# A change to a kernel

A Trainium2 kernel in Tile for eight cores. Each change is traced through the code before it is run; then its result is given, and at the end why.

## The inputs

From the reference program:

~~~python
kernel_name = 'mk_seq_postln_d1_jaxref_r8_731139'
~~~

The reference program's inputs, by name, type and shape, before any split over the cores:

~~~text
L0_attn_inputs_embeds: bfloat16 [8, 256, 128]
L0_attn_Wqkv: bfloat16 [12, 384, 128]
L0_attn_bqkv: bfloat16 [12, 384]
L0_attn_Wproj: bfloat16 [12, 128, 128]
L0_attn_bproj: bfloat16 [12, 128]
L0_ffn_q_w: bfloat16 [128, 128]
L0_ffn_k_w: bfloat16 [128, 128]
L0_ffn_v_w: bfloat16 [128, 128]
L0_ffn_out_w: bfloat16 [128, 128]
L0_ffn_gate_w: bfloat16 [128, 128]
L0_ffn_gate_b: bfloat16 [128]
L0_ffn_scale_w: bfloat16 [16, 8]
L0_ffn_n1_g: bfloat16 [128]
L0_ffn_n1_b: bfloat16 [128]
L0_ffn_n2_g: bfloat16 [128]
L0_ffn_n2_b: bfloat16 [128]
L0_ffn_moe_gate_w: bfloat16 [128, 8]
L0_ffn_moe_gate_b: bfloat16 [8]
L0_ffn_w1: bfloat16 [8, 128, 256]
L0_ffn_b1: bfloat16 [8, 256]
L0_ffn_ln_g: bfloat16 [8, 256]
L0_ffn_ln_b: bfloat16 [8, 256]
L0_ffn_w2: bfloat16 [8, 256, 128]
L0_ffn_b2: bfloat16 [8, 128]
L0_ffn_res_scale: bfloat16 [8]
~~~

## The kernel

This version passes the check below.

~~~python
import ml_dtypes
import numpy as np
from concourse import mybir
BF = mybir.dt.bfloat16
F32 = mybir.dt.float32
U32 = mybir.dt.uint32
ALU = mybir.AluOpType
ACT = mybir.ActivationFunctionType
AX = mybir.AxisListType
NL = 12
NE = 7
SC = 8.0 ** -0.5
EPS = 1e-5
ENG = {mybir.EngineType.PE, mybir.EngineType.DVE, mybir.EngineType.Activation}
C_ID, C_ID2, C_BLK, C_TRI, C_IOTA, C_CM = 0, 128, 256, 384, 400, 416
C_SEL = C_CM + 512
CW = C_SEL + 256
def input_shard_spec():
    return {"L0_attn_inputs_embeds": (("core_a", "core_b", "hbm"), None, None)}
def kernel(tc, ins, outs):
    nc = tc.nc
    V, S, G, T, SP = nc.vector, nc.scalar, nc.gpsimd, nc.tensor, nc.sync
    def I(n):
        a = ins["L0_" + n]
        return a[(slice(None),) * len(a.shape)]
    x_in = I("attn_inputs_embeds")
    out = outs[0]
    with tc.sbuf_pool(name="const", bufs=1) as cp, tc.sbuf_pool(name="work", bufs=2) as wk:
        def ct(shape, dt, name):
            return cp.tile(shape, dt, name=name)
        bf = ml_dtypes.bfloat16
        cst = np.zeros((128, CW), dtype=bf)
        p = np.arange(128)
        eye = np.eye(128)
        cst[:, C_ID:C_ID + 128] = eye
        cst[:, C_ID2:C_ID2 + 128] = 2 * eye
        blk_np = (p[:, None] // 8 == p[None, :] // 8).astype(np.float32)
        cst[:, C_BLK:C_BLK + 128] = blk_np
        cst[:, C_TRI:C_TRI + NL] = p[:, None] <= np.arange(NL)[None, :]
        cst[:, C_IOTA:C_IOTA + 8] = np.arange(8)[None, :]
        for j in range(4):
            cst[:, C_CM + 128 * j:C_CM + 128 * (j + 1)] = ((p // 8) % 4 == j)[None, :]
        for i in range(2):
            cst[:, C_SEL + 128 * i:C_SEL + 128 * (i + 1)] = (p % 32 == i)[:, None]
        cst_d = nc.inline_tensor(cst, name="cst_tab")
        K = ct([128, CW], BF, "K")
        xT0 = ct([128, 256], BF, "xT0")
        WqkvT = [ct([128, 384], BF, f"WqkvT{l}") for l in range(NL)]
        WpT = ct([128, NL, 128], BF, "WpT")
        Wp = ct([128, NL, 128], BF, "Wp")
        bq = ct([128, 384], BF, "bq")
        bp = ct([128, 128], BF, "bp")
        V.memset(bq[:], 0.0)
        V.memset(bp[:], 0.0)
        wq_src = I("attn_Wqkv")
        wp_src = I("attn_Wproj")
        SP.dma_start_transpose(out=xT0[:].unsqueeze(1), in_=x_in[0])
        S.dma_start(out=K[:, 0:C_CM], in_=cst_d[:, 0:C_CM])
        S.dma_start(out=bq[:NL], in_=I("attn_bqkv"))
        S.dma_start(out=bp[:NL], in_=I("attn_bproj"))
        SP.dma_start_transpose(out=WqkvT[0][:].unsqueeze(1), in_=wq_src[0])
        SP.dma_start(out=Wp[:, 0:2], in_=wp_src[0:2].rearrange("l a b -> a l b"))
        SP.dma_start_transpose(out=WqkvT[1][:].unsqueeze(1), in_=wq_src[1])
        SP.dma_start_transpose(out=WpT[:, 0:2].rearrange("p l c -> p (l c)").unsqueeze(1), in_=wp_src[0:2].rearrange("l a b -> (l a) b"))
        SP.dma_start_transpose(out=WqkvT[2][:].unsqueeze(1), in_=wq_src[2])
        SP.dma_start_transpose(out=WqkvT[3][:].unsqueeze(1), in_=wq_src[3])
        SP.dma_start(out=Wp[:, 2:6], in_=wp_src[2:6].rearrange("l a b -> a l b"))
        SP.dma_start_transpose(out=WpT[:, 2:6].rearrange("p l c -> p (l c)").unsqueeze(1), in_=wp_src[2:6].rearrange("l a b -> (l a) b"))
        for l in range(4, 7):
            SP.dma_start_transpose(out=WqkvT[l][:].unsqueeze(1), in_=wq_src[l])
        SP.dma_start(out=Wp[:, 6:12], in_=wp_src[6:12].rearrange("l a b -> a l b"))
        SP.dma_start_transpose(out=WpT[:, 6:12].rearrange("p l c -> p (l c)").unsqueeze(1), in_=wp_src[6:12].rearrange("l a b -> (l a) b"))
        for l in range(7, 12):
            SP.dma_start_transpose(out=WqkvT[l][:].unsqueeze(1), in_=wq_src[l])
        qw = ct([128, 128], BF, "qw"); kw = ct([128, 128], BF, "kw"); vw = ct([128, 128], BF, "vw")
        ow = ct([128, 128], BF, "ow"); gw = ct([128, 128], BF, "gw")
        for t, n in ((qw, "q_w"), (kw, "k_w"), (vw, "v_w"), (ow, "out_w"), (gw, "gate_w")):
            G.dma_start(out=t[:], in_=I("ffn_" + n))
        scol = ct([128, 1], BF, "scol")
        G.dma_start(out=scol[:], in_=I("ffn_scale_w").rearrange("h (d o) -> (h d) o", o=1))
        gbcol = ct([128, 1], BF, "gbcol")
        G.dma_start(out=gbcol[:], in_=I("ffn_gate_b").rearrange("(d o) -> d o", o=1))
        G.dma_start(out=K[:, C_CM:CW], in_=cst_d[:, C_CM:CW])
        lnr = ct([128, 4, 128], BF, "lnr")
        for i, n in enumerate(("n1_g", "n1_b", "n2_g", "n2_b")):
            SP.dma_start(out=lnr[:, i], in_=I("ffn_" + n).partition_broadcast(128))
        mgw = ct([128, 8], BF, "mgw")
        SP.dma_start(out=mgw[:], in_=I("ffn_moe_gate_w"))
        mgb = ct([128, 8], BF, "mgb")
        SP.dma_start(out=mgb[:], in_=I("ffn_moe_gate_b").partition_broadcast(128))
        W1 = ct([128, NE, 256], BF, "W1")
        SP.dma_start(out=W1[:], in_=I("ffn_w1")[1:8].rearrange("e c f -> c e f"))
        W2 = ct([128, NE, 2, 128], BF, "W2")
        for fc in range(2):
            SP.dma_start(out=W2[:, :, fc], in_=I("ffn_w2")[1:8, fc * 128:(fc + 1) * 128].rearrange("e p d -> p e d"))
        tab = ct([128, 3, 256], BF, "tab")
        tab2 = ct([128, 129], BF, "tab2")
        G.memset(tab[:], 0.0)
        G.memset(tab2[:], 0.0)
        for i, n in enumerate(("b1", "ln_g", "ln_b")):
            SP.dma_start(out=tab[:8, i], in_=I("ffn_" + n))
        SP.dma_start(out=tab2[:8, 0:128], in_=I("ffn_b2"))
        SP.dma_start(out=tab2[:8, 128:129], in_=I("ffn_res_scale").rearrange("(e o) -> e o", o=1))
        ident = K[:, C_ID:C_ID + 128]
        id2 = K[:, C_ID2:C_ID2 + 128]
        blk = K[:, C_BLK:C_BLK + 128]
        tri = K[:, C_TRI:C_TRI + NL]
        sel = [K[:, C_SEL + 128 * i:C_SEL + 128 * (i + 1)] for i in range(2)]
        iota = K[:, C_IOTA:C_IOTA + 8]
        ones = ct([128, 128], BF, "ones")
        V.memset(ones[:], 1.0)
        epsc = ct([128, 1], F32, "epsc")
        V.memset(epsc[:], EPS)
        warm = ct([128, 1], F32, "warm")
        S.activation(warm[:], epsc[:], ACT.Sqrt)
        mask = ct([128, 128], F32, "mask")
        V.tensor_scalar(mask[:], blk, SC, None, op0=ALU.mult)
        va = ct([128, 2, 16, 9], BF, "va")
        G.memset(va[:, :, :, 8:9], 1.0)
        mq = [ct([128, 128], BF, f"mq{u}") for u in range(8)]
        for u in range(8):
            G.memset(mq[u][:], 0.0)
        oh = [ct([128, 128], BF, f"oh{i}") for i in range(2)]
        for i in range(2):
            G.memset(oh[i][:], 0.0)
        def ln_stats(chunks, name, mid=None):
            st = wk.tile([128, 2, 6], F32, name="st_" + name)
            mv = wk.tile([128, 2, 2], F32, name="mv_" + name)
            sd = wk.tile([128, 2], F32, name="sd_" + name)
            r = wk.tile([128, 2], F32, name="rs_" + name)
            for i in range(2):
                V.bn_stats(st[:, i], chunks[i])
            for i in range(2):
                V.bn_aggr(mv[:, i], st[:, i])
            S.activation(sd[:], mv[:, :, 1], ACT.Sqrt, bias=epsc[:, 0:1])
            if mid:
                mid(mv)
            V.reciprocal(r[:], sd[:])
            return mv, r
        h = [ct([128, 128], BF, f"h{i}") for i in range(2)]
        qcol = ct([128, NL], F32, "qcol")
        cbp = ct([128, NL], F32, "cbp")
        BDq = ct([128, 128], BF, "BDq")
        kwm = ct([128, 4, 128], BF, "kwm")
        with tc.psum_pool(name="pl", bufs=1) as pp:
            def pt(shape, tag, dt=F32, bufs=1):
                return pp.tile(shape, dt, name=tag, tag=tag, bufs=bufs)
            xv = xT0[:].rearrange("c (p j) -> c j p", j=2)
            with tc.manual_schedule(engines=ENG):
                XZ = pt([128, 512], "XZ")
                Xa = XZ[:, 0:256]
                Za = XZ[:, 256:512].rearrange("p (j c) -> p j c", j=2)
                def mmx(o, lhsT, rhs, start):
                    T.matmul(o, lhsT=lhsT, rhs=rhs, start=start, stop=True, skip_group_check=True)
                def kv_bias(l):
                    ps = [pt([128, 512], f"pkv{j}")[:, 0:256] for j in range(2)]
                    for j in range(2):
                        mmx(ps[j][:], K[:, C_ID + l:C_ID + l + 1].to_broadcast([128, 128]), bq[:, 128:384], True)
                    return ps
                def kv_x(ps, xs, l):
                    for j in range(2):
                        mmx(ps[j][:], xs[j], WqkvT[l][:, 128:384], False)
                def kv_evac(ps):
                    KV = [wk.tile([128, 256], BF, name=f"KV{j}", tag=f"KV{j}", bufs=2) for j in range(2)]
                    V.tensor_copy(KV[0][:], ps[0][:])
                    S.copy(KV[1][:], ps[1][:])
                    return KV
                def mk_P(l):
                    pP = pt([128, 384], "P")
                    mmx(pP[:], Wp[:, l], WqkvT[l + 1][:], True)
                    return pP
                pq = pt([128, 256], "pq")
                pkv = kv_bias(0)
                kv_x(pkv, [xv[:, 0], xv[:, 1]], 0)
                KV = kv_evac(pkv)
                mmx(pq[:], WqkvT[0][:, 0:128], xv, True)
                c0 = pt([128, 384], "P")
                mmx(c0[:, 0:NL], bq[:, 0:128], K[:, C_ID:C_ID + NL], True)
                mmx(c0[:, NL:2 * NL], bp[:], tri, True)
                S.copy(qcol[:], c0[:, 0:NL])
                S.copy(cbp[:], c0[:, NL:2 * NL])
                qT = wk.tile([128, 256], BF, name="qT", tag="qT", bufs=2)
                S.activation(qT[:], pq[:], ACT.Identity, bias=qcol[:, 0:1])
                mmx(Xa, ident, xv, True)
                xh = wk.tile([128, 256], BF, name="xh", tag="xh", bufs=2)
                pP = mk_P(0)
                for l in range(NL):
                    last = l == NL - 1
                    pM = pt([128, 128], "pM")
                    T.matmul(pM[:], lhsT=KV[0][:, 0:128], rhs=KV[0][:, 128:256], start=True, stop=False)
                    T.matmul(pM[:], lhsT=KV[1][:, 0:128], rhs=KV[1][:, 128:256], start=False, stop=True)
                    if l == 0:
                        for j in range(2):
                            mmx(Za[:, j], xv[:, j], id2, False)
                            mmx(Za[:, j], ones[:], bp[:], False)
                        S.activation(xh[:], Xa, ACT.Identity, bias=cbp[:, 0:1])
                    if not last:
                        P = wk.tile([128, 384], BF, name="P", tag="Ps", bufs=2)
                        V.tensor_copy(P[:], pP[:])
                        npkv = kv_bias(l + 1)
                        if l + 1 < NL - 1:
                            pP = mk_P(l + 1)
                    M = wk.tile([128, 128], BF, name="M", tag="M", bufs=2)
                    V.tensor_tensor(M[:], pM[:], mask[:], op=ALU.mult)
                    y = [wk.tile([128, 128], BF, name=f"y{j}", tag=f"y{j}", bufs=2) for j in range(2)]
                    for j in range(2):
                        py = pt([128, 128], f"py{j}")
                        mmx(py[:], M[:], qT[:, j * 128:(j + 1) * 128], True)
                        (V.tensor_copy if j == 0 else S.copy)(y[j][:], py[:])
                    if not last:
                        kv_x(npkv, [xh[:, 0:128], xh[:, 128:256]], l + 1)
                        npq = pt([128, 256], "pq")
                        mmx(npq[:], WqkvT[l + 1][:, 0:128], xh[:], True)
                        for j in range(2):
                            mmx(npkv[j][:], y[j][:], P[:, 128:384], False)
                        KV = kv_evac(npkv)
                        for j in range(2):
                            mmx(npq[:, j * 128:(j + 1) * 128], P[:, 0:128], y[j][:], False)
                        qT = wk.tile([128, 256], BF, name="qT", tag="qT", bufs=2)
                        S.activation(qT[:], npq[:], ACT.Identity, bias=qcol[:, l + 1:l + 2])
                        if l < NL - 2:
                            for j in range(2):
                                mmx(Xa[:, j * 128:(j + 1) * 128], WpT[:, l], y[j][:], False)
                    for j in range(2):
                        mmx(Za[:, j], y[j][:], WpT[:, l], False)
                    if l < NL - 2:
                        xh = wk.tile([128, 256], BF, name="xh", tag="xh", bufs=2)
                        S.activation(xh[:], Xa, ACT.Identity, bias=cbp[:, l + 1:l + 2])
                    if l == 8:
                        BD = ct([128, 128], BF, "BD")
                        sc32 = ct([128, 1], F32, "sc32")
                        G.tensor_copy(sc32[:], scol[:])
                        gbh = ct([128, 1], F32, "gbh")
                        G.tensor_scalar(gbh[:], gbcol[:], 0.5, None, op0=ALU.mult)
                        V.tensor_scalar(BD[:], blk, sc32[:, 0:1], None, op0=ALU.mult)
                        G.tensor_tensor(kwm[:], kw[:].unsqueeze(1).to_broadcast([128, 4, 128]),
                                        K[:, C_CM:C_SEL].rearrange("p (j d) -> p j d", j=4), op=ALU.mult)
                    if l == 10:
                        pqt = pt([128, 128], "P", dt=BF)
                        T.transpose(pqt[:], qw[:], ident)
                        qwT = ct([128, 128], BF, "qwT")
                        S.copy(qwT[:], pqt[:])
                        pbd = pt([128, 128], "P")
                        mmx(pbd[:], qwT[:], BD[:], True)
                        S.copy(BDq[:], pbd[:])
                pd = pt([128, 512], "pkv0")
                for _ in range(8):
                    mmx(pd[:], ident, K[:, 0:512], True)
                mv, r = ln_stats([Za[:, 0], Za[:, 1]], "l1")
                S.activation(warm[:], epsc[:], ACT.Exp)
                for i in range(2):
                    V.tensor_scalar(h[i][:], Za[:, i], mv[:, i, 0:1], r[:, i:i + 1], op0=ALU.subtract, op1=ALU.mult)
        hT = ct([128, 256], BF, "hT")
        km = [ct([128, 256], BF, f"km{j}") for j in range(4)]
        qs = ct([128, 256], BF, "qs")
        hb = ct([128, 2, 128], F32, "hb")
        x1 = [ct([128, 128], BF, f"x1{i}") for i in range(2)]
        x2 = ct([128, 2, 128], F32, "x2")
        with tc.psum_pool(name="pa", bufs=1) as pp:
            def pt(shape, tag, dt=F32, bufs=1):
                return pp.tile(shape, dt, name=tag, tag=tag, bufs=bufs)
            def mmx(o, lhsT, rhs, start=True):
                T.matmul(o, lhsT=lhsT, rhs=rhs, start=start, stop=True, skip_group_check=True)
            with tc.manual_schedule(engines=ENG):
                pot = pt([128, 512], "po")
                po = pot[:, 0:288].rearrange("p (i h d) -> p i h d", i=2, h=16)
                trr = pot[:, 288:352].bitcast(BF)
                UN = [(0, 0), (1, 0), (0, 1), (1, 1), (2, 0), (3, 0), (2, 1), (3, 1)]
                def s_tile():
                    return pt([128, 2, 256], "S", bufs=3)
                def st_tile():
                    return pt([128, 2, 2, 256], "ST", bufs=2)
                pth = [pt([128, 128], "ST", dt=BF, bufs=2) for _ in range(2)]
                for j in range(2):
                    T.transpose(pth[j][:], h[j][:], ident)
                V.tensor_copy(hT[:, 0:128], pth[0][:])
                S.copy(hT[:, 128:256], pth[1][:])
                pz, pq, pk0 = pt([128, 256], "S", bufs=3), pt([128, 256], "S", bufs=3), pt([128, 256], "S", bufs=3)
                pk13 = pt([128, 4, 256], "ST", bufs=2)
                pv = pt([128, 2, 128], "ST", bufs=2)
                mmx(pz[:], BDq[:], hT[:])
                mmx(pq[:], qw[:], hT[:])
                mmx(pk0[:], kwm[:, 0], hT[:])
                for j in range(1, 4):
                    mmx(pk13[:, j - 1], kwm[:, j], hT[:])
                for j in range(2):
                    mmx(pv[:, j], hT[:, j * 128:(j + 1) * 128], vw[:])
                th = wk.tile([128, 256], F32, name="th")
                S.activation(th[:], pz[:], ACT.Tanh, scale=0.5)
                S.activation(km[0][:], pk0[:], ACT.Copy, scale=SC)
                V.scalar_tensor_tensor(qs[:], th[:], 1.0, pq[:], op0=ALU.add, op1=ALU.mult)
                S.activation(km[1][:], pk13[:, 0], ACT.Copy, scale=SC)
                S.copy(va[:, :, :, 0:8], pv[:].rearrange("p i (h d) -> p i h d", h=16))
                for j in range(2, 4):
                    S.activation(km[j][:], pk13[:, j - 1], ACT.Copy, scale=SC)
                SB, EX, STT, EXI = {}, {}, {}, {}
                def s_ops(k):
                    j, gp = UN[k // 2]
                    g = 2 * gp + k % 2
                    SB[k] = ps = s_tile()
                    sl = slice(32 * g, 32 * g + 32)
                    return [lambda i=i: mmx(ps[:, i], qs[sl, i * 128:(i + 1) * 128], km[j][sl]) for i in range(2)]
                def s_max(k):
                    g = 2 * UN[k // 2][1] + k % 2
                    V.tensor_reduce(mq[k // 2][:, 32 * g:32 * g + 2], SB[k][:], axis=AX.X, op=ALU.max, negate=True)
                def kq_ops(u):
                    j, gp = UN[u]
                    if u == 7:
                        STT[u] = st = [s_tile() for _ in range(2)]
                    else:
                        tl = st_tile()
                        STT[u] = st = [tl[:, g] for g in range(2)]
                        EXI[u] = tl[:]
                    ops = []
                    for kc in range(2):
                        for g2 in range(2):
                            sl = slice(32 * (gp * 2 + g2), 32 * (gp * 2 + g2) + 32)
                            ops.append(lambda g2=g2, kc=kc, sl=sl: mmx(st[g2][:, kc], km[j][sl, kc * 128:(kc + 1) * 128], qs[sl, :], kc == 0))
                    return ops
                def m_mm(u, mT):
                    st = STT[u]
                    gp = UN[u][1]
                    for kc in range(2):
                        for i in range(2):
                            for g2 in range(2):
                                sl = slice(32 * (2 * gp + g2), 32 * (2 * gp + g2) + 32)
                                mmx(st[g2][:, kc, i * 128:(i + 1) * 128], sel[i][sl, :], mT[sl, :], False)
                def trans(u):
                    tr = trr
                    T.transpose(tr, mq[u][:], ident)
                    return tr
                def mT_evac(u, tr, eng):
                    mT = wk.tile([128, 128], BF, name="mT", tag="mT", bufs=3)
                    eng(mT[:], tr)
                    return mT
                def expo(u):
                    EX[u] = ex = wk.tile([128, 2, 2, 256], BF, name="ex", tag="ex", bufs=4)
                    if u < 7:
                        S.activation(ex[:], EXI[u], ACT.Exp)
                    else:
                        for g2 in range(2):
                            S.activation(ex[:, g2], STT[u][g2][:], ACT.Exp)
                def pvm(u):
                    j, gp = UN[u]
                    for g2 in range(2):
                        hd = (gp * 2 + g2) * 4 + j
                        for qc in range(2):
                            for kc in range(2):
                                mmx(po[:, qc, hd], EX[u][:, g2, kc, qc * 128:(qc + 1) * 128], va[:, kc, hd], kc == 0)
                for k in range(2):
                    for f in s_ops(k):
                        f()
                for u in range(9):
                    for _ in range((6, 2, 2, 0, 0, 0, 0, 0, 0)[u]):
                        mmx(pot[:, 352:512], ident, K[:, 0:160])
                    if u >= 1:
                        tr = trans(u - 1)
                    sa = s_ops(2 * u + 2) if u < 7 else []
                    kq = kq_ops(u - 1) if u >= 1 else []
                    sb = s_ops(2 * u + 3) if u < 7 else []
                    if 1 <= u < 8:
                        mmx(STT[u - 1][0].rearrange("p a b -> p (a b)")[:, 0:320], ident, K[:, 0:320])
                    order = sa[:1] + kq[:2] + sa[1:] + kq[2:] + sb
                    for f in order:
                        f()
                    if u < 7:
                        s_max(2 * u)
                        s_max(2 * u + 1)
                    if u == 7:
                        s_max(14)
                        mT = mT_evac(6, tr, V.tensor_copy)
                        s_max(15)
                        m_mm(6, mT)
                    elif u >= 1:
                        mT = mT_evac(u - 1, tr, V.tensor_copy if u == 8 else S.copy)
                        m_mm(u - 1, mT)
                    if u == 8:
                        pvm(4)
                    if 3 <= u < 7 or u == 8:
                        pvm(u - 3)
                    if u >= 2:
                        expo(u - 2)
                expo(7)
                pvm(6)
                pvm(7)
                rl = wk.tile([128, 2, 16], F32, name="rl")
                at = [wk.tile([128, 16, 8], BF, name=f"at{i}") for i in range(2)]
                aT = [wk.tile([128, 128], BF, name=f"aT{i}") for i in range(2)]
                tg = [wk.tile([128, 128], BF, name=f"tg{i}") for i in range(2)]
                ga = [wk.tile([128, 128], BF, name=f"ga{i}") for i in range(2)]
                x1p = [wk.tile([128, 128], F32, name=f"x1p{i}") for i in range(2)]
                t1 = [wk.tile([128, 128], F32, name=f"t1{i}") for i in range(2)]
                V.reciprocal(rl[:], po[:, :, :, 8])
                for i in range(2):
                    V.tensor_tensor(at[i][:], po[:, i, :, 0:8], rl[:, i].unsqueeze(2).to_broadcast([128, 16, 8]), op=ALU.mult)
                pat = [pt([128, 128], "S", dt=BF, bufs=3) for _ in range(2)]
                dm = pt([128, 2, 512], "ST", bufs=2)
                pgt_ = pt([128, 2, 512], "ST", bufs=2)
                pg = [pgt_[:, i, 0:128] for i in range(2)]
                def warm_pe(n):
                    for _ in range(n):
                        mmx(dm[:, 0, 0:256], ident, K[:, 0:256])
                warm_pe(3)
                for i in range(2):
                    T.transpose(pat[i][:], at[i][:].rearrange("p h d -> p (h d)"), ident)
                    (V.tensor_copy if i == 0 else S.copy)(aT[i][:], pat[i][:])
                warm_pe(1)
                for i in range(2):
                    mmx(pg[i], gw[:], aT[i][:])
                    S.activation(tg[i][:], pg[i], ACT.Tanh, scale=0.5, bias=gbh[:, 0:1])
                    V.scalar_tensor_tensor(ga[i][:], tg[i][:], 1.0, aT[i][:], op0=ALU.add, op1=ALU.mult)
                warm_pe(2)
                for i in range(2):
                    pw = pt([128, 128], "S", bufs=3)
                    mmx(pw[:], ga[i][:], ow[:])
                    V.scalar_tensor_tensor(x1p[i][:], pw[:], 0.5, h[i][:], op0=ALU.mult, op1=ALU.add)
                warm_pe(9)
                mv, r = ln_stats([x1p[0][:], x1p[1][:]], "n1", mid=lambda mv: [
                    V.scalar_tensor_tensor(t1[i][:], x1p[i][:], mv[:, i, 0:1], lnr[:, 0], op0=ALU.subtract, op1=ALU.mult) for i in range(2)])
                for i in range(2):
                    V.scalar_tensor_tensor(x1[i][:], t1[i][:], r[:, i:i + 1], lnr[:, 1], op0=ALU.mult, op1=ALU.add)
            for i in range(2):
                G.tensor_scalar(x2[:, i], x1[i][:], 2.0, None, op0=ALU.mult)
                G.tensor_tensor(hb[:, i], h[i][:], lnr[:, 3], op=ALU.add)
        with tc.psum_pool(name="pm", bufs=1) as pp:
            def pt(shape, tag, dt=F32, bufs=1):
                return pp.tile(shape, dt, name=tag, tag=tag, bufs=bufs)
            def mmx(o, lhsT, rhs, start=True):
                T.matmul(o, lhsT=lhsT, rhs=rhs, start=start, stop=True, skip_group_check=True)
            with tc.manual_schedule(engines=ENG):
                x1T = [wk.tile([128, 128], BF, name=f"x1T{i}") for i in range(2)]
                plg = [pt([128, 8], "hh", bufs=2) for i in range(2)]
                pbt = [pt([128, 2, 256], "pb", bufs=4) for _ in range(4)]
                def warm_pe(t, n):
                    for _ in range(n):
                        mmx(t, ident, K[:, 0:256])
                for i in range(2):
                    mmx(plg[i][:], ident, mgb[:])
                for i in range(2):
                    px = pt([128, 128], "tr", dt=BF, bufs=2)
                    T.transpose(px[:], x1[i][:], ident)
                    (V.tensor_copy if i == 0 else S.copy)(x1T[i][:], px[:])
                warm_pe(pbt[3][:, 0], 1)
                for i in range(2):
                    mmx(plg[i][:], x1T[i][:], mgw[:], False)
                warm_pe(pbt[3][:, 0], 5)
                mx = [wk.tile([128, 8], F32, name=f"mx{i}") for i in range(2)]
                ix = [wk.tile([128, 8], U32, name=f"ix{i}") for i in range(2)]
                ch = [wk.tile([128, 1], F32, name=f"ch{i}") for i in range(2)]
                for i in range(2):
                    V.max(mx[i][:], plg[i][:])
                for i in range(2):
                    V.max_index(ix[i][:], mx[i][:], plg[i][:])
                for i in range(2):
                    V.tensor_tensor(ch[i][:], ix[i][:, 0:1], ix[i][:, 1:2], op=ALU.max)
                for i in range(2):
                    V.tensor_scalar(oh[i][:, 0:8], iota, ch[i][:, 0:1], None, op0=ALU.is_equal)
                B = ct([128, 8, 256], BF, "B")
                xm = ct([128, 8, 256], BF, "xm")
                ohT = [wk.tile([128, 128], BF, name=f"ohT{i}") for i in range(2)]
                sg = [wk.tile([128, 256], BF, name=f"sg{i}") for i in range(2)]
                rs = wk.tile([128, 2], F32, name="rs")
                for k in range(4):
                    for i in range(2):
                        for e in range(2 * k, min(2 * k + 2, NE)):
                            mmx(pbt[k][:, e % 2, i * 128:(i + 1) * 128], oh[i][:, e + 1:e + 2].to_broadcast([128, 128]), ident)
                pot_ = []
                for i in range(2):
                    pot_.append(pt([128, 128], "tr", dt=BF, bufs=2))
                    T.transpose(pot_[i][:], oh[i][:], ident)
                def xmul(sl, src):
                    n = sl.stop - sl.start
                    for i in range(2):
                        c = slice(i * 128, (i + 1) * 128)
                        V.tensor_tensor(xm[:, sl, c], x1T[i][:].unsqueeze(1).to_broadcast([128, n, 128]), src[:, :, c], op=ALU.mult)
                ph = [pt([128, 256], "hh", bufs=2) for i in range(2)]
                def w1mm(sl, first=False):
                    for e in range(sl.start, sl.stop):
                        for i in range(2):
                            mmx(ph[i][:], xm[:, e, i * 128:(i + 1) * 128], W1[:, e], first and e == sl.start)
                s0, s1, s2, s3 = slice(0, 2), slice(2, 4), slice(4, 6), slice(6, 7)
                xmul(s0, pbt[0][:])
                S.copy(B[:, s1], pbt[1][:])
                S.copy(B[:, s2], pbt[2][:])
                S.copy(B[:, s3], pbt[3][:, 0:1])
                for i in range(2):
                    S.copy(ohT[i][:], pot_[i][:])
                S.copy(B[:, s0], pbt[0][:])
                xmul(s1, B[:, s1])
                xmul(s2, B[:, s2])
                xmul(s3, B[:, s3])
                w1mm(s0, True)
                w1mm(s1)
                w1mm(s2)
                for i in range(2):
                    mmx(ph[i][:], ohT[i][:], tab[:, 0], False)
                w1mm(s3)
                pgt = [pt([128, 2, 128], "pb", bufs=4) for _ in range(2)]
                for i in range(2):
                    psg = pt([128, 256], "tr", bufs=2)
                    mmx(psg[:], ohT[i][:], tab[:, 1])
                    S.copy(sg[i][:], psg[:])
                for i in range(2):
                    for fc in range(2):
                        mmx(pgt[i][:, fc], tab[:, 2, fc * 128:(fc + 1) * 128], ohT[i][:], fc == 0)
                prs = pt([128, 2], "tr", bufs=2)
                for i in range(2):
                    mmx(prs[:, i:i + 1], ohT[i][:], tab2[:, 128:129])
                ohf = wk.tile([128, 2, 8], F32, name="ohf")
                for i in range(2):
                    G.tensor_copy(ohf[:, i], oh[i][:, 0:8])
                gT = ct([128, 2, 256], BF, "gT")
                hn = [wk.tile([128, 256], BF, name=f"hn{i}") for i in range(2)]
                t2 = [wk.tile([128, 256], BF, name=f"t2{i}") for i in range(2)]
                dm = pt([128, 512], "pb", bufs=4)
                warm_pe(dm[:, 0:256], 8)
                def lnmid(mv):
                    V.scalar_tensor_tensor(t2[0][:], ph[0][:], mv[:, 0, 0:1], sg[0][:], op0=ALU.subtract, op1=ALU.mult)
                mv, r = ln_stats([ph[0][:], ph[1][:]], "ex", mid=lnmid)
                V.tensor_scalar(hn[0][:], t2[0][:], r[:, 0:1], None, op0=ALU.mult)
                V.scalar_tensor_tensor(t2[1][:], ph[1][:], mv[:, 1, 0:1], sg[1][:], op0=ALU.subtract, op1=ALU.mult)
                V.tensor_scalar(hn[1][:], t2[1][:], r[:, 1:2], None, op0=ALU.mult)
                for i in range(2):
                    for fc in range(2):
                        mmx(pgt[i][:, fc], hn[i][:, fc * 128:(fc + 1) * 128], ident, False)
                    S.activation(gT[:, :, i * 128:(i + 1) * 128], pgt[i][:], ACT.Gelu)
                po = [pt([128, 128], "hh", bufs=2) for i in range(2)]
                for i in range(2):
                    mmx(po[i][:], ohT[i][:], tab2[:, 0:128])
                S.copy(rs[:], prs[:])
                warm_pe(dm[:, 0:256], 2)
                py = [pt([128, 256], "pb", bufs=4) for _ in range(2)]
                for i in range(2):
                    for fc in range(2):
                        mmx(py[i][:], gT[:, fc, i * 128:(i + 1) * 128], W2[:, 5:7, fc], fc == 0)
                ym = [wk.tile([128, 2, 128], BF, name=f"ym{i}") for i in range(2)]
                for i in range(2):
                    for k in range(2):
                        S.activation(ym[i][:, k], py[i][:, k * 128:(k + 1) * 128], ACT.Copy, scale=ohf[:, i, 6 + k:7 + k])
                gm = [wk.tile([128, 2, 256], BF, name=f"gm{e}") for e in range(5)]
                for e in (4, 0, 1, 2, 3):
                    (G if e == 4 else V).tensor_tensor(gm[e][:], gT[:], B[:, e].unsqueeze(1).to_broadcast([128, 2, 256]), op=ALU.mult)
                def w2mm(e):
                    for i in range(2):
                        for fc in range(2):
                            mmx(po[i][:], gm[e][:, fc, i * 128:(i + 1) * 128], W2[:, e, fc], False)
                for e in (0, 1, 2, 4):
                    w2mm(e)
                for i in range(2):
                    for k in range(2):
                        mmx(po[i][:], ident, ym[i][:, k], False)
                w2mm(3)
                u = wk.tile([128, 2, 128], F32, name="u")
                for i in range(2):
                    V.scalar_tensor_tensor(u[:, i], po[i][:], rs[:, i:i + 1], x2[:, i], op0=ALU.mult, op1=ALU.add)
            mv, r = ln_stats([u[:, 0], u[:, 1]], "n2")
            w = wk.tile([128, 2, 128], F32, name="w")
            t3 = wk.tile([128, 2, 128], F32, name="t3")
            for i in range(2):
                V.scalar_tensor_tensor(t3[:, i], u[:, i], mv[:, i, 0:1], lnr[:, 2], op0=ALU.subtract, op1=ALU.mult)
            for i in range(2):
                V.scalar_tensor_tensor(w[:, i], t3[:, i], r[:, i:i + 1], hb[:, i], op0=ALU.mult, op1=ALU.add)
            mv, r = ln_stats([w[:, 0], w[:, 1]], "fin")
            mine = ct([128, 256], BF, "mine")
            for i in range(2):
                V.tensor_scalar(mine[:, i * 128:(i + 1) * 128], w[:, i], mv[:, i, 0:1], r[:, i:i + 1], op0=ALU.subtract, op1=ALU.mult)
        every = ct([128, 8, 256], BF, "every")
        with tc.collective(replica_groups=[list(range(8))], shared_outs=[every[:]], sems=1) as cc:
            (recv,) = cc.sems
            cc.remote_dma_broadcast_einops(every[:], mine[:], remote_sem=recv, repeat="R p f -> S p R f")
            cc.wait_inc(recv, 16, acquire=[every[:]])
        SP.dma_start(out=out.rearrange("r (p j) c -> p r (j c)", j=2), in_=every[:])
~~~

## The check

Each version is built for the chip and then run in the instruction-level simulator with its race detector on. The run must end, and the outputs must be finite and agree with the reference within bounds. A version can fail by a data race, a semaphore race, a deadlock, NaN or inf, wrong values, a read of memory that it has not written, or a refusal by the build. The simulator fills memory that was never written with NaN and refuses most reads of bytes that still belong to an earlier tile. Tile gives a tile its slot at its first write; tiles of one tag take their slots in the order in which the code first writes them, while other ready work may be reordered; a deadlock over slots is found when the kernel is built. The race detector takes semaphore waits and drains, with what follows from them, as order. Queue order serves between TensorE's matmuls and transposes, except in the row-tile case below; on another engine it does not order a compute instruction's write after an earlier compute instruction's read, whatever the distance. It also counts as data races, when nothing orders them, two engines on one PSUM bank and 32-partition quadrant, reads included; two matmuls from different row tiles of one tiling mode into one bank and quadrant; and two Pool instructions in which different Q7 cores both read or both write the same 16 partitions, the cores being counted from each operand's start partition. A wait on an engine's compute instruction covers its earlier compute instructions. Most reads of SBUF or PSUM bytes last written under another tensor's name are refused, padding included.

## Change 1, to the kernel above

~~~diff
--- before.py
+++ after.py
@@ -1,6 +1,8 @@
 import ml_dtypes
 import numpy as np
 from concourse import mybir
+from concourse.libnrt import PhysicalAddress
+from concourse.replica_groups import get_dma_mask_from_physical, logical_to_physical_core_id
 BF = mybir.dt.bfloat16
 F32 = mybir.dt.float32
 U32 = mybir.dt.uint32
@@ -9,6 +11,7 @@
 AX = mybir.AxisListType
 NL = 12
 NE = 7
+NQ = 8
 SC = 8.0 ** -0.5
 EPS = 1e-5
 ENG = {mybir.EngineType.PE, mybir.EngineType.DVE, mybir.EngineType.Activation}
@@ -567,6 +570,15 @@
         every = ct([128, 8, 256], BF, "every")
         with tc.collective(replica_groups=[list(range(8))], shared_outs=[every[:]], sems=1) as cc:
             (recv,) = cc.sems
-            cc.remote_dma_broadcast_einops(every[:], mine[:], remote_sem=recv, repeat="R p f -> S p R f")
-            cc.wait_inc(recv, 16, acquire=[every[:]])
+            for arm in tc.SwitchCoreId([mybir.EngineType.Pool], n=128):
+                rank = arm.logical % 8
+                dst = logical_to_physical_core_id(arm.logical - rank, 0)
+                pa = PhysicalAddress.from_phys(dst)
+                free = get_dma_mask_from_physical(arm.pa.phys, dst)
+                eng = [e for e in range(16) if free >> e & 1][:NQ]
+                assert len(eng) == NQ
+                cc.remote_dma(every[:, rank], mine[:], remote_sem=recv, pid=pa.pnc, routing_id=pa.rid,
+                              dma_engine_mask=sum(1 << e for e in eng))
+                if rank == 0:
+                    cc.wait_inc(recv, 8 * NQ, acquire=[every[:]])
         SP.dma_start(out=out.rearrange("r (p j) c -> p r (j c)", j=2), in_=every[:])
~~~

### Trace

1. The hunks, in order.
 - The imports add `PhysicalAddress`, `get_dma_mask_from_physical` and `logical_to_physical_core_id`. They touch no memory.
 - `NQ = 8` is a new constant, the number of DMA engines per sender.
 - The tail removes `remote_dma_broadcast_einops` and the unconditional `cc.wait_inc(recv, 16, acquire=[every[:]])`.
 - It adds a Pool-side `SwitchCoreId` with 128 arms. Each arm holds one `cc.remote_dma` into `every[:, rank]`, and a wait for `8 * NQ` stands only under `if rank == 0`.
 - The buffers touched are `every` [128, 8, 256] BF, `mine` [128, 256] BF and the semaphore `recv`. The final SP store is unchanged.

2. Do the new names collide with anything? `NQ`, `dst`, `pa`, `free`, `eng`, `rank` and `arm` are Python values. `pa` is also the name string of an earlier PSUM pool, but that is a string and not a variable. `every` and `mine` keep their allocations, so no SBUF grows. This closes.

3. Are the shapes legal? `mine[:]` is [128, 256] and `every[:, rank]` is [128, 256], both BF in SBUF with partitions in dim 0. Each partition row is 512 bytes. Slot `rank` covers bytes 512·rank to 512·rank + 511 of the 4096-byte row: rank 0 takes 0–511, rank 3 takes 1536–2047 and rank 7 takes 3584–4095. The eight senders are disjoint, so no two writes overlap.

4. Where does each core send?
 - Arm 0: rank 0, and `arm.logical - rank` is 0.
 - Arm 3: rank 3, base 0.
 - Arm 7: rank 7, base 0.
 - Arms 8 to 127 compute bases 8, 16 and so on up to 120, and are not selected when the replica group is `list(range(8))`.

 Hence all eight running cores name the physical core of logical core 0 as the destination. No arm names core 1 to 7 as a destination.

5. Does the count meet the wait? The old code had each receiver wait for 16 over 8 senders, that is 2 per sender. This agrees with 16 engines divided among 8 destinations, one increment per engine. The new mask has exactly `NQ` = 8 bits, enforced by `assert len(eng) == NQ`. If each engine posts one increment, core 0 receives 8·8 = 64, and `8 * NQ` = 64. Only the full value passes the wait. The Trainium skill's DMA page says each participating engine's last descriptor is a strongly ordered +1 that lands only after that engine's data, so 64 at core 0 means all eight slots have landed. Core 0 neither hangs nor wakes early on these numbers.

6. Can `assert len(eng) == NQ` stop the build? `get_dma_mask_from_physical(arm.pa.phys, dst)` is not printed, so the number of permitted engines between each pair is unknown. No verdict rests on it.

7. Is `mine` complete before it is sent? Two `V.tensor_scalar` instructions write columns 0–127 and 128–255 of `mine`. The remote DMA reads `mine[:]`, and Tile tracks that read against both writes, so the sends follow them. `mine` is not written again afterwards, so no later write can meet the send's read.

8. Does the semaphore admit ambiguous increments? `recv` is waited on once at core 0, for the sum of everything sent. No partial value is used and no second stream shares it. On cores 1 to 7 nothing increments it and nothing waits, so this is neither a semaphore race nor a deadlock.

9. Who writes `every` on cores 1 to 7 before it is read? Searching the names: `every = ct([128, 8, 256], BF, "every")` allocates it, with no memset. The only writes are `cc.remote_dma(every[:, rank], mine[:], ...)`, whose target is core 0 by step 4. Even the core's own slot is not filled: core 3 writes slot 3 of core 0, not of itself. In the old code the broadcast filled all eight slots on all eight cores, and `wait_inc` with acquire stood on each of them.

10. Do cores 1 to 7 still read it? The last line, `SP.dma_start(out=out.rearrange("r (p j) c -> p r (j c)", j=2), in_=every[:])`, stands outside the switch and after the collective block. It has no rank condition, so all eight cores run it. On core 1 the read covers 128 partitions by 4096 bytes of a tile written by nobody. `every` is a fresh tile of the bufs=1 const pool, which stays open to the end, so its bytes hold the never-written fill, NaN. They then go to `out` on seven cores.

11. Could those seven outputs be ignored? No output sharding is printed; only `input_shard_spec` is. If only core 0's output were compared, the values would be right there, since step 5 fills all its slots. The read itself is still a read of memory that was never written, which the check names as a failure. How the check picks cores is not on the printed lines.

12. Core 0's own store: does it follow the wait? The wait carries `acquire=[every[:]]` on Pool inside the arm, and the SP store reads the same tile, so Tile orders the store after it. Core 0 is sound.

13. Weighing. The certain event on every schedule is the store of `every` on cores 1 to 7, with no writer anywhere on those cores. The engine-mask assertion is only possible, and the counts close. The forecast is a read of never-written memory, with NaN as what it carries. The chance of passing rests on whether the cores other than 0 are examined at all.

Verdict before the run: it reads memory that it has not written, or goes out of bounds (chance of passing: 36 in 100).

### Result

The version read memory that it had not written, or went out of bounds.

~~~text
concourse.bass_interp.WorkerFailure: Worker process crashed during simulation: 7 (exit code 1)
Worker 7 raised RuntimeError: Attempt to read data for sbuf tensor every_1392 (id: 249) accessed memory that's uninitialized
~~~

## Trying a fix

Steps 4, 9 and 10 found this. The message's `every_1392` is tile `every`, refused on worker 7, to which no arm sends. The unconditional SP store reads all eight slots on every core, so in this fix each sender reaches eight destinations and the wait stands on every core.

~~~diff
--- before.py
+++ after.py
@@ -573,12 +573,12 @@
             for arm in tc.SwitchCoreId([mybir.EngineType.Pool], n=128):
                 rank = arm.logical % 8
-                dst = logical_to_physical_core_id(arm.logical - rank, 0)
-                pa = PhysicalAddress.from_phys(dst)
-                free = get_dma_mask_from_physical(arm.pa.phys, dst)
-                eng = [e for e in range(16) if free >> e & 1][:NQ]
-                assert len(eng) == NQ
-                cc.remote_dma(every[:, rank], mine[:], remote_sem=recv, pid=pa.pnc, routing_id=pa.rid,
-                              dma_engine_mask=sum(1 << e for e in eng))
-                if rank == 0:
-                    cc.wait_inc(recv, 8 * NQ, acquire=[every[:]])
+                for peer in range(8):
+                    dst = logical_to_physical_core_id(arm.logical - rank + peer, 0)
+                    pa = PhysicalAddress.from_phys(dst)
+                    free = get_dma_mask_from_physical(arm.pa.phys, dst)
+                    eng = [e for e in range(16) if free >> e & 1][:NQ]
+                    assert len(eng) == NQ
+                    cc.remote_dma(every[:, rank], mine[:], remote_sem=recv, pid=pa.pnc, routing_id=pa.rid,
+                                  dma_engine_mask=sum(1 << e for e in eng))
+            cc.wait_inc(recv, 8 * NQ, acquire=[every[:]])
         SP.dma_start(out=out.rearrange("r (p j) c -> p r (j c)", j=2), in_=every[:])
~~~

Each core now sends its slot to all eight cores, itself included, so each `every` gains eight disjoint slots. With one increment per engine, `recv` reaches 8·8 = 64 everywhere, and the store after the switch waits for it. Two risks remain: the mask toward peers 1 to 7 may hold fewer than eight engines and stop the build at the assertion, and the increment per engine is not yet proven. Both are moderate. Chance of passing: 70 in 100.

The patched version passed the check.

The run confirms that the patched build ends without the refusal; it was not run on a chip. The assertion held for every peer, and eight increments per sender meet 64. It cures the fault, but gives up delivery to core 0 alone. The count must indeed be announced on every core: where an arm announces less, the join pads it, and that padding would meet the store's count without standing for the arrival of any slot. A store limited to core 0 was not tried.

## Why change 1 failed

The rule that decides the case comes from the stated check: the simulator refuses most reads of SBUF bytes never written, this store's read of `every` among them. Before the change, `repeat="R p f -> S p R f"` pushed all eight slices to every core, which protected the unconditional store.

The wait under `if rank == 0` executes nothing itself; the join pads the other arms' count up to 64. A count alone gives the tile no writer.

On a chip (not run) an unwritten SBUF read would put leftover bytes in those seven outputs.

The trace in hindsight. Steps 4, 9 and 10 decided it, in what they say of the destination, the missing writer and the unconditional store.

Step 8 is false in "nothing increments it and nothing waits": the join pads those arms to 64 and the store there waits for it. Step 12 is false in "The wait carries `acquire=[every[:]]` on Pool": the call only declares the count, and the store waits. Step 10 is false in "They then go to `out`": the simulator refused the read. Step 13 is false for the same reason in "with NaN as what it carries".

The failing run settles step 6 for core 0 as destination, since the simulation started, and the patched version settles it for all eight peers. Step 11's doubt stays open: the patched version fills every core's tile, so its pass does not show whether seven other outputs are compared.

To carry over. When an all-to-all push is changed to sends aimed at one core, check on each other core who writes the gathered tile before any later unconditional read of it. A wait inside one arm does not supply those bytes.
